# A change to a kernel

A Trainium2 kernel in raw Bass. Each change is traced through the code before it is run; then its result is given, and at the end why.

## The inputs

From the reference program:

~~~python
kernel_name = 'mk_macaron_d1_jaxref_r8_326379'
_drawn_inputs = setup_inputs
def setup_inputs(seed: int=0):
    np.random.seed(seed)
    _w = jnp.asarray
    def _L0_attn_setup():
        import jax, jax.numpy as jnp
        import numpy as np
        H = 16
        G = 4
        MAX_POS = 128
        key = jax.random.key(seed)
        ks = jax.random.split(key, 6)
        B, T, D = (8, 128, 128)
        hd = D // H
        s = 0.02
        return {'x': jax.random.normal(ks[0], (B, T, D), jnp.float32), 'Wq': jax.random.normal(ks[1], (D, D), jnp.float32) * s, 'Wk': jax.random.normal(ks[2], (hd * G, D), jnp.float32) * s, 'Wv': jax.random.normal(ks[3], (hd * G, D), jnp.float32) * s, 'Wo': jax.random.normal(ks[4], (D, D), jnp.float32) * s, 'E': jax.random.normal(ks[5], (2 * MAX_POS - 1, hd), jnp.float32) * s}
    _L0_attn_in = _L0_attn_setup()
    def _L0_ffn_setup():
        import jax, jax.numpy as jnp
        import numpy as np
        D_MODEL = 128
        M = 64
        INNER = 16
        key = jax.random.key(seed)
        ks = jax.random.split(key, 9)
        def init(k, shape, fan_in):
            bound = 1.0 / np.sqrt(fan_in)
            return jax.random.uniform(k, shape, jnp.float32, -bound, bound)
        x = jax.random.normal(ks[0], (16, 512, D_MODEL), dtype=jnp.float32)
        Win = init(ks[1], (D_MODEL, M), D_MODEL)
        bin_ = init(ks[2], (M,), D_MODEL)
        W1 = init(ks[3], (M, INNER), 1)
        b1 = init(ks[4], (M, INNER), 1)
        W2 = init(ks[5], (M, INNER), INNER)
        b2 = init(ks[6], (M,), INNER)
        Wout = init(ks[7], (M, D_MODEL), M)
        bout = init(ks[8], (D_MODEL,), M)
        return {'x': x, 'Win': Win, 'bin_': bin_, 'W1': W1, 'b1': b1, 'W2': W2, 'b2': b2, 'Wout': Wout, 'bout': bout}
    _L0_ffn_in = _L0_ffn_setup()
    _d = {'L0_attn_x': _L0_attn_in['x'], 'L0_attn_Wq': _L0_attn_in['Wq'], 'L0_attn_Wk': _L0_attn_in['Wk'], 'L0_attn_Wv': _L0_attn_in['Wv'], 'L0_attn_Wo': _L0_attn_in['Wo'], 'L0_attn_E': _L0_attn_in['E'], 'L0_ffn_Win': _L0_ffn_in['Win'], 'L0_ffn_bin_': _L0_ffn_in['bin_'], 'L0_ffn_W1': _L0_ffn_in['W1'], 'L0_ffn_b1': _L0_ffn_in['b1'], 'L0_ffn_W2': _L0_ffn_in['W2'], 'L0_ffn_b2': _L0_ffn_in['b2'], 'L0_ffn_Wout': _L0_ffn_in['Wout'], 'L0_ffn_bout': _L0_ffn_in['bout']}
    _x0 = _d['L0_attn_x']
    _d['L0_attn_x'] = jax.random.normal(jax.random.fold_in(jax.random.key(seed), 1), (2, 1024, 128), dtype=_x0.dtype)
    del _x0
    return _d
def setup_inputs(seed=0):
    import zlib
    import numpy as np
    out = dict(_drawn_inputs(seed))
    spreads = {}
    factors = {'L0_attn_Wq': 8.0,
     'L0_attn_Wk': 8.0,
     'L0_attn_Wv': 8.0,
     'L0_attn_Wo': 8.0,
     'L0_attn_E': 8.0,
     'L0_ffn_bin_': 8.0}
    for name, (base, spread) in spreads.items():
        noise = np.random.default_rng([zlib.crc32(name.encode()), seed]).standard_normal(out[name].shape)
        drawn = base * np.exp(spread * noise) if base else spread * noise
        out[name] = jnp.asarray(drawn.astype(out[name].dtype))
    for name, factor in factors.items():
        out[name] = (out[name] * factor).astype(out[name].dtype)
    return out
~~~

## The kernel

This version passes the check below. Parts that the changes do not touch are left out, as marked.

~~~python
from contextlib import ExitStack
import concourse.bass as bass
from concourse import mybir
F32 = mybir.dt.float32
BF16 = mybir.dt.bfloat16
ALU = mybir.AluOpType
ACT = mybir.ActivationFunctionType
AX_X = mybir.AxisListType.X
P = 128
B, T, D = 2, 1024, 128
H, G, HD = 16, 4, 8
REACH = 127
NE = 2 * REACH + 1
M, INNER = 64, 16
EPS = 1e-5
NT = B * T // P
QT = T // P
UNITS = B * H // 2
SETS = 4
BANK = 512
WIN = 3 * P
QEW = 256
# ... lines 23 to 29 left out
PE_UNITS, ACT_UNITS = 8, 4
OWN_UNITS = INNER - PE_UNITS - ACT_UNITS
# ... lines 32 to 35 left out
Q_LEAD = 20
Q_FIRST = QT + QT // 2
# ... lines 38 to 42 left out
def wait(eng, sem, value):
    if isinstance(value, int) and value <= 0:
        return
    eng.wait_ge(sem, value)
# ... lines 47 to 56 left out
def ahead(at, lead):
    return at[0], at[1] + lead
def slot_no(at, times=1, plus=0):
    return at[0] * (BODY * times) + (at[1] * times + plus)
def unit_no(at, times=1, plus=0):
# ... lines 62 to 68 left out
def within(static, lead, count=SLOTS):
    return static is None or 0 <= static + lead < count
def macaron_attention(nc, x, w_rows, w_channels, E_t, e_masks, k_shift, b_out, out):
    with ExitStack() as ctx:
        def sb(name, shape, dt):
            return ctx.enter_context(nc.sbuf_tensor(name, shape, dt))
        def sem(name):
            return ctx.enter_context(nc.semaphore(name))
        q_parts = nc.dram_tensor("q_parts", [2 * UNITS, QD, T], BF16, kind="Internal").ap()
        k_parts = nc.dram_tensor("k_parts", [B, 2 * G, 3 * HD, T], BF16, kind="Internal").ap()
        qe_dram = nc.dram_tensor("qe_dram", [SETS * 2, SLOT], F32, kind="Internal").ap()
        ps = ctx.enter_context(nc.psum_tensor("ps", [P, 8, BANK], F32))
        MISC, OUT_BANK, T_BANK, S_BANK = 0, 1, 2, 4
        ident = sb("ident", [P, P], F32)
        x1 = sb("x1", [P, NT, D], F32)
        attn = sb("attn", [P, QT, B * D], F32)
        v_all = sb("v_all", [P, B, G, QT, 32], F32)
        w_row = sb("w_row", [P, M + D + 3 * G * HD + D], F32)
        at_q, at_k, at_v, at_o = M, M + D, M + D + 2 * G * HD, M + D + 3 * G * HD
        win, wq, wk = w_row[:, 0:M], w_row[:, at_q:at_k], w_row[:, at_k:at_v]
        wv, wo = w_row[:, at_v:at_o], w_row[:, at_o:at_o + D]
        w_chan = sb("w_chan", [P, 3 * INNER + 2 + D], F32)
        bin_c, w1_c, b1_c = w_chan[:, 0:1], w_chan[:, 1:1 + INNER], w_chan[:, 1 + INNER:1 + 2 * INNER]
        w2_c = w_chan[:, 1 + 2 * INNER:1 + 3 * INNER]
        b2_c, wout = w_chan[:, 1 + 3 * INNER:2 + 3 * INNER], w_chan[:, 2 + 3 * INNER:]
        kshift = sb("kshift", [2 * G * HD, 1], F32)
        bout = sb("bout", [P, D], F32)
# ... lines 96 to 99 left out
        bias = sb("bias", [P, SETS, 2, QT, WIN], F32)
        q_set = sb("q_set", [P, SETS, 2, T], BF16)
# ... lines 102 to 116 left out
        def part(cols, dt=F32):
            words = cols if dt == F32 else cols // 2
# ... lines 119 to 150 stand in the diff
        channels_loaded = sem("channels_loaded")
        e_loaded = sem("e_loaded")
# ... lines 153 to 158 left out
        diag_ready = sem("diag_ready")
        bout_halved = sem("bout_halved")
        e_step = sem("e_step")
        e_ready = sem("e_ready")
        pads_written = sem("pads_written")
        stats_ready = sem("stats_ready")
        mean_ready = sem("mean_ready")
        var_ready = sem("var_ready")
        rstd_ready = sem("rstd_ready")
        xn_ready = sem("xn_ready")
        xnt_in_psum = sem("xnt_in_psum")
        xnt_by_act = sem("xnt_by_act")
        xnt_by_dve = sem("xnt_by_dve")
# ... lines 172 to 178 stand in the diff
        own_step = sem("own_step")
        g_step = sem("g_step")
        g_ready = sem("g_ready")
        y_in_psum = sem("y_in_psum")
        x_new = sem("x_new")
        q_in_psum = sem("q_in_psum")
        k_in_psum = sem("k_in_psum")
        v_in_psum = sem("v_in_psum")
        q_scaled = sem("q_scaled")
        k_shifted = sem("k_shifted")
        q_split_step = sem("q_split_step")
        k_split_step = sem("k_split_step")
        v_cleared = sem("v_cleared")
        v_ready = sem("v_ready")
        q_stored = sem("q_stored")
        k_stored = sem("k_stored")
# ... lines 195 to 197 left out
        qe_staged = sem("qe_staged")
# ... lines 199 to 217 left out
        at_in_psum = sem("at_in_psum")
        at_by_act = sem("at_by_act")
        at_by_dve = sem("at_by_dve")
        proj_in_psum = sem("proj_in_psum")
        x2_ready = sem("x2_ready")
        out_stored = sem("out_stored")
        pool_passed = sem("pool_passed")
        sp_passed = sem("sp_passed")
# ... lines 226 to 240 stand in the diff
            sp.wait_ge(q_cleared, 1)
            sp.dma_start(q_parts[:, 3 * HD:QD, :].rearrange("u r t -> u (r t)"),
                         q_set[0:2 * UNITS, :, :, :].rearrange("p s h t -> p (s h t)")[:, 0:3 * T]
                         ).then_inc(pads_written, 16)
            def store_q(b):
# ... lines 246 to 257 stand in the diff
                for h in range(2):
                    for i, r in enumerate((0, 3, 5)):
                        times = Q_PART.count(i)
                        end = QD if i == 2 else HD * i + HD
                        src = one(q_parts.rearrange("(u h) r t -> u h r t", h=2)[:, h, HD * i:end, :], u)
                        rows = HB * h + HD * r
                        if times > 1:
                            src = src.rearrange("(o d) t -> o d t", o=1).broadcast_to([times, HD, T])
                        sp.dma_start(q_set[rows:rows + times * (end - HD * i), s, h, :], src).then_inc(q_loaded[s], 16)
# ... lines 267 to 298 left out
            def load_skewed(u, s, h):
                sp.wait_ge(qe_stored[h], 16 * u + 16)
                hold(sp, sp_passed)
                wait(sp, st_ready, 4 * QT * (u - SETS + 1))
                hold(sp, sp_passed)
                z = 2 * s + h
                src = bass.AP(qe_dram.tensor, z * SLOT + P - 1, [[QEW - 1, P], [P * QEW, QT], [1, WIN]])
                sp.dma_start(bias[:, s, h, :, :], src).then_inc(bias_loaded[h], 16)
# ... lines 307 to 326 left out
            sp.wait_ge(k_ones, 1)
            store_q(0)
            sp.wait_ge(q_stored, 48)
            sp.wait_ge(pads_written, 48)
            load_q(0, 0)
            store_k(0)
# ... lines 333 to 348 stand in the diff
                step(i, i % SETS, i, (i + 3) // 2)
            with sp.Fori(0, LOOPS) as turn:
                for j in range(SETS):
                    step(turn * SETS + (1 + j), (1 + j) % SETS, None, turn * 2 + (2 + j // 2))
            for i in range(1 + LOOPS * SETS, UNITS):
# ... lines 354 to 360 stand in the diff
            pool.memset(ident[:], 0.0).then_inc(ident_zero, 1)
            pool.wait_ge(ident_zero, 1)
            pool.affine_select(out=ident[:], in_=ident[:], compare_op=ALU.not_equal, fill=1.0, base=0,
                               pattern=[[-1, P]], channel_multiplier=1).then_inc(ident_ready, 1)
# ... lines 365 to 395 stand in the diff
                hold(pool, pool_passed)
                pool.tensor_copy(q_last[:, h, :], qe_stage[:, h, :, NE - 1:NE].rearrange("p t o -> p (t o)")
# ... lines 398 to 422 left out
            with pool.Fori(0, LOOPS) as turn:
                for j in range(SETS):
                    step(turn * SETS + (1 + j), (1 + j) % SETS, None)
            for i in range(1 + LOOPS * SETS, UNITS):
# ... lines 427 to 482 stand in the diff
                        act.wait_ge(st_ready, slot_no(at, 4, t + 1))
                        if t == 0:
# ... lines 485 to 540 stand in the diff
                        dve.wait_ge(g_step, 2 * n)
# ... lines 542 to 573 stand in the diff
            dve.tensor_scalar(e_rel, e_rev, e_rev[:, 0:1], None, ALU.subtract).then_inc(e_step, 1)
            dve.wait_ge(e_step, 2)
            dve.tensor_copy(e_part[:, 0, :], e_rel).then_inc(e_step, 1)
            dve.wait_ge(e_step, 3)
            dve.tensor_tensor(e_rest, e_rel, e_part[:, 0, :], ALU.subtract).then_inc(e_step, 1)
            dve.wait_ge(e_step, 4)
            dve.tensor_copy(e_part[:, 1, :], e_rest).then_inc(e_step, 1)
            dve.wait_ge(e_step, 5)
            dve.tensor_tensor(e_part[:, 2, :], e_rest, e_part[:, 1, :], ALU.subtract).then_inc(e_step, 1)
            dve.wait_ge(e_step, 6)
            dve.tensor_scalar(e_rows[:], e_part[:, 0, :], e_mask[:, 0:1], None, ALU.mult).then_inc(e_ready, 1)
            for i in (1, 2):
# ... lines 586 to 614 stand in the diff
                s, tile = set_of(at), 2 * key_tile(at) + which
                h, qt, par = tile // QT, tile % QT, s % 2
                near = len(near_tiles(qt)) * P
                first = (near_tiles(qt)[0] - qt + 1) * P
                base = S_BANK + 2 * which
                cols = ps[:, base:base + 2, :].rearrange("p b n -> p (b n)")
                if qt == 0:
                    dve.wait_ge(bias_ready, unit_no(at, 2, h + 1))
                dve.wait_ge(scores_ready, slot_no(at, 2, which + 1))
                wait(dve, near_done, slot_no(at, 2, which - 1))
# ... lines 625 to 664 left out
            def slot(at, static):
# ... lines 666 to 674 left out
                if key_tile(at) == 1 and within(static, -QT):
                    normalise(ahead(at, -QT))
                if within(static, S_LEAD):
                    score_max(s_at, 1)
# ... lines 679 to 753 stand in the diff
                s, tile = set_of(at), 2 * key_tile(at) + which
                h, qt = tile // QT, tile % QT
                near = near_tiles(qt)
                order = near + [kt for kt in range(QT) if kt not in near]
                wait(pe, near_done, slot_no(at, 2, which - 1))
                wait(pe, far_done, slot_no(at, 2, which - 1))
# ... lines 760 to 814 left out
            def slot(at, static):
# ... lines 816 to 831 left out
                if within(static, Q_LEAD) and (static is None or static + Q_LEAD >= Q_FIRST):
                    if (kt == QT - M_LEAD + 1 and within(static, M_LEAD)) or static == -M_LEAD:
                        pe.wait_ge(max_step, unit_no(ahead(at, M_LEAD), 5, 1))
                    if kt == 2 and within(static, -QT):
                        pe.wait_ge(attn_ready, unit_no(ahead(at, -QT), 2, 4))
# ... lines 837 to 844 left out
                if kt == 1 and within(static, -QT):
                    misc_free(at, static, True)
                    outputs_to_rows(ahead(at, -QT))
                if within(static, 0):
# ... lines 849 to 873 stand in the diff
    import concourse.bacc as bacc
# ... lines 875 to 877 left out
    win, wq, wk, wv, wo = (np.asarray(L0_ffn_Win), np.asarray(L0_attn_Wq).T, np.asarray(L0_attn_Wk).T,
# ... lines 879 to 896 left out
    for name, a in arrays.items():
        a = np.ascontiguousarray(a)
        feeds[f"in_{name}"] = a
        args.append(nc.dram_tensor(f"in_{name}", a.shape, my.dt.from_np(a.dtype), kind="ExternalInput").ap())
    args.append(nc.dram_tensor("out", [B * T, D], F32, kind="ExternalOutput").ap())
# ... lines 902 to 904 left out
~~~

## The check

Each version is built for the chip and then run in the instruction-level simulator with its race detector on. The run must end, and the outputs must be finite and agree with the reference within bounds. A version can fail by a data race, a semaphore race, a deadlock, NaN or inf, wrong values, a read of memory that it has not written, or a refusal by the build. The simulator fills memory that was never written with NaN and refuses most reads of bytes that still belong to an earlier tile.

## Change 1, to the kernel above

~~~diff
--- before.py
+++ after.py
@@ -119,32 +119,36 @@
             v = room[:, used[0]:used[0] + words]
             used[0] += words
             return v if dt == F32 else v.bitcast(dt)
+        def tiles(cols=QT * D):
+            return part(cols).rearrange("p (t d) -> p t d", d=D)
         w2_diag = part(PE_UNITS * P).rearrange("p (j n) -> p j n", j=PE_UNITS)
-        x_in = part(NT * D).rearrange("p (t d) -> p t d", t=NT)
-        xn = part(NT * D).rearrange("p (t d) -> p t d", t=NT)
-        xn_t = part(NT * D)
-        x_biased = part(NT * D).rearrange("p (t d) -> p t d", t=NT)
-        s_t = part(T)
-        hidden = part(4 * T).rearrange("p (j t) -> p j t", j=4)
+        x_in, xn, xn_t, x_biased = [tiles()], [tiles()], [part(T)], [tiles()]
+        hidden = part(4 * BANK).rearrange("p (j t) -> p j t", j=4)
+        s_t = part(T).rearrange("p (b t) -> p b t", b=B)
+        hidden_dve = part(ACT_UNITS * BANK).rearrange("p (j t) -> p j t", j=ACT_UNITS)
+        hidden_own, h_pre = part(BANK), part(BANK)
+        g_sum = part(T).rearrange("p (b t) -> p b t", b=B)
+        g_t = part(T).rearrange("p (b t) -> p b t", b=B)
         stats = part(NT * 6).rearrange("p (t s) -> p t s", t=NT)
         mean_var = part(NT * 2).rearrange("p (t s) -> p t s", t=NT)
         var_eps = part(NT)
         rstd = part(NT)
-        hidden_flat = hidden.rearrange("p j t -> p (j t)")
-        q_rest = part(NT * D)
-        k_rest = hidden_flat[0:2 * G * HD, 0:NT * D]
-        q32 = hidden_flat[:, NT * D:2 * NT * D]
-        k32 = x_biased.rearrange("p t d -> p (t d)")[0:2 * G * HD, :]
-        q_split = part(3 * NT * D, BF16).rearrange("p (s t) -> p s t", s=3)
-        k_split_full = part(3 * NT * D, BF16)
-        k_split = k_split_full[0:2 * G * HD, :].rearrange("p (s t) -> p s t", s=3)
-        q_split_words = q_split.rearrange("p s t -> p (s t)").bitcast(F32)
-        hidden_dve = q_split_words[:, 0:2 * T].rearrange("p (j t) -> p j t", j=2)
-        hidden_own = q_split_words[:, 2 * T:3 * T]
-        k_split_words = k_split_full.bitcast(F32)
-        h_pre, g_sum, g_t = (k_split_words[:, T * i:T * i + T] for i in range(3))
-        e_rev, e_rel, e_rest, e_low = part(QEW), part(QEW), part(QEW), part(QEW)
-        e_part = part(3 * QEW, BF16).rearrange("p (s w) -> p s w", s=3)
+        e_rev = part(QEW)
+        q_split, k_split = [], []
+        for b in range(B):
+            if b == 1:
+                for room_of_b in (x_in, xn, x_biased):
+                    room_of_b.append(tiles())
+                xn_t.append(part(T))
+            q_split.append(part(3 * T, BF16).rearrange("p (s t) -> p s t", s=3))
+            k_split.append(part(3 * T, BF16)[0:2 * G * HD, :].rearrange("p (s t) -> p s t", s=3))
+        e_room = q_split[1].rearrange("p s t -> p (s t)").bitcast(F32)
+        e_rel, e_rest = e_room[:, 0:QEW], e_room[:, QEW:2 * QEW]
+        e_part = e_room[:, 2 * QEW:4 * QEW].bitcast(BF16)[:, 0:3 * QEW].rearrange("p (s w) -> p s w", s=3)
+        q32 = [v.rearrange("p t d -> p (t d)") for v in xn]
+        q_rest = [v.rearrange("p t d -> p (t d)") for v in x_in]
+        k32 = [v.rearrange("p t d -> p (t d)")[0:2 * G * HD, :] for v in x_biased]
+        k_rest = [v[0:2 * G * HD, :] for v in xn_t]
         assert used[0] <= SETS * 2 * QT * WIN
         x_loaded = [sem(f"x_loaded{c}") for c in range(2)]
         rows_loaded = sem("rows_loaded")
@@ -172,7 +176,6 @@
         x_biased_ready = sem("x_biased_ready")
         s_in_psum = sem("s_in_psum")
         s_by_act = sem("s_by_act")
-        s_by_dve = sem("s_by_dve")
         h_by_act = sem("h_by_act")
         h_used = sem("h_used")
         h_for_dve = sem("h_for_dve")
@@ -226,15 +229,19 @@
         x_dram = x.rearrange("(t p) d -> p t d", p=P)
         out_dram = out.rearrange("(t p) d -> p t d", p=P)
         Q_LOADS, KV_LOADS = 6, 7
+        def bank(b, i):
+            return 4 * b + i
+        def flat(v):
+            return v.rearrange("p t d -> p (t d)")
         block = ctx.enter_context(nc.Block())
         def near_tiles(qt):
             return [kt for kt in (qt - 1, qt, qt + 1) if 0 <= kt < QT]
-        def qe_bank(n):
+        def bank_of_qe(n):
             return OUT_BANK if n is not None and n < Q_FIRST and n % 2 else MISC
         @block.sync
         def _(sp):
             for c in range(2):
-                sp.dma_start(x_in[:, 8 * c:8 * c + 8, :], x_dram[:, 8 * c:8 * c + 8, :]).then_inc(x_loaded[c], 16)
+                sp.dma_start(x_in[c], x_dram[:, 8 * c:8 * c + 8, :]).then_inc(x_loaded[c], 16)
             sp.wait_ge(consts_ready, 2)
             sp.dma_start(qe_dram[:, 0:P], zeros[:]).then_inc(pads_written, 16)
             sp.dma_start(qe_dram[:, SLOT - P:SLOT], zeros[:]).then_inc(pads_written, 16)
@@ -246,12 +253,12 @@
                 sp.wait_ge(q_split_step, 5 * b + 5)
                 for i in range(3):
                     dst = q_parts[b * H:(b + 1) * H, HD * i:HD * i + HD, :]
-                    sp.dma_start(dst, q_split[:, i, b * T:(b + 1) * T]).then_inc(q_stored, 16)
+                    sp.dma_start(dst, q_split[b][:, i, :]).then_inc(q_stored, 16)
             def store_k(b):
                 sp.wait_ge(k_split_step, 5 * b + 5)
                 for i in range(3):
                     dst = k_parts[b, :, HD * i:HD * i + HD, :]
-                    sp.dma_start(dst, k_split[:, i, b * T:(b + 1) * T]).then_inc(k_stored, 16)
+                    sp.dma_start(dst, k_split[b][:, i, :]).then_inc(k_stored, 16)
             def load_q(u, s):
                 wait(sp, pv_done, QT * (u - SETS) + QT)
                 hold(sp, sp_passed)
@@ -333,16 +340,17 @@
             load_q(1, 1)
             store_qe(0, 0, 0)
             sp.wait_ge(k_stored, 48)
-            sp.wait_ge(v_ready, NT)
+            sp.wait_ge(v_ready, QT)
             load_kv(0, 0)
             store_qe(0, 0, 1)
             load_skewed(0, 0, 0)
             load_skewed(0, 0, 1)
             store_qe(1, 1, 0)
             load_kv(0, 1)
+            load_skewed(1, 1, 0)
             store_q(1)
             store_k(1)
-            load_skewed(1, 1, 0)
+            sp.wait_ge(v_ready, NT)
             sp.wait_ge(q_stored, 96)
             sp.wait_ge(k_stored, 96)
             for i in range(-1, 1):
@@ -354,7 +362,7 @@
                 step(i, i % SETS, i, (i + 3) // 2)
             for c in range(4):
                 sp.wait_ge(x_new, 4 + c + 1)
-                sp.dma_start(out_dram[:, 4 * c:4 * c + 4, :], xn[:, 4 * c:4 * c + 4, :]).then_inc(out_stored, 16)
+                sp.dma_start(out_dram[:, 4 * c:4 * c + 4, :], xn[c // 2][:, 4 * (c % 2):4 * (c % 2) + 4, :]).then_inc(out_stored, 16)
             sp.wait_ge(out_stored, 64)
         @block.gpsimd
         def _(pool):
@@ -365,31 +373,34 @@
             pool.memset(minus_half[:], -0.5).then_inc(consts_ready, 1)
             pool.memset(zeros[:], 0.0).then_inc(consts_ready, 1)
             pool.wait_ge(consts_ready, 2)
-            def rstd_of(f):
-                for c in range(4):
-                    cols = slice(4 * c, 4 * c + 4)
-                    pool.wait_ge(var_ready, 4 * f + c + 1)
+            def rstd_of(r):
+                for c in range(2):
+                    cols = slice(QT * (r % B) + 4 * c, QT * (r % B) + 4 * c + 4)
+                    pool.wait_ge(var_ready, 2 * r + c + 1)
                     pool.tensor_tensor(rstd[:, cols], var_eps[:, cols], minus_half[:, cols], ALU.pow
                                        ).then_inc(rstd_ready, 1)
             def diagonals():
                 for j in range(PE_UNITS):
                     pool.tensor_scalar(w2_diag[:, j, :], ident[:], w2_c[:, j:j + 1], None, ALU.mult).then_inc(diag_ready, 1)
-            def x_biased_of(src):
-                bout_all = bout[:].rearrange("p (o d) -> p o d", o=1).broadcast_to([P, NT, D])
-                pool.tensor_tensor(x_biased, src, bout_all, ALU.add).then_inc(x_biased_ready, 1)
+            def x_biased_of(b, src):
+                bout_all = bout[:].rearrange("p (o d) -> p o d", o=1).broadcast_to([P, QT, D])
+                pool.tensor_tensor(x_biased[b], src, bout_all, ALU.add).then_inc(x_biased_ready, 1)
             rstd_of(0)
+            rstd_of(1)
             pool.wait_ge(channels_loaded, 16)
             pool.wait_ge(ident_ready, 1)
             diagonals()
             pool.wait_ge(bout_loaded, 16)
             pool.tensor_scalar(bout[:], bout[:], 0.5, None, ALU.mult).then_inc(bout_halved, 1)
             pool.wait_ge(bout_halved, 1)
-            x_biased_of(x_in)
+            for b in range(B):
+                x_biased_of(b, x_in[b])
             pool.memset(v_all[:], 0.0).then_inc(v_cleared, 1)
             pool.wait_ge(v_cleared, 1)
             pool.memset(v_all[:, :, :, :, HD:HD + 1], 1.0).then_inc(v_cleared, 1)
+            rstd_of(2)
             pool.memset(k_set[:], 1.0).then_inc(k_ones, 1)
-            rstd_of(1)
+            rstd_of(3)
             def keep_last(u, h):
                 pool.wait_ge(qe_staged, 8 * u + 4 * h + 4)
                 wait(pool, bias_fixing, 2 * (2 * (u - 1) + h + 1))
@@ -427,56 +438,65 @@
                 step(i, i % SETS, i)
             pool.wait_ge(st_ready, 4 * QT * (UNITS - SETS + 1))
             diagonals()
-            rstd_of(2)
-            x_biased_of(x1[:])
+            for b in range(B):
+                rstd_of(4 + b)
+            for b in range(B):
+                x_biased_of(b, x1[:, QT * b:QT * b + QT, :])
         @block.scalar
         def _(act):
-            def xn_t_copy(f):
-                for c in (0, 2):
-                    act.wait_ge(xnt_in_psum, 4 * f + c + 1)
-                    act.copy(xn_t[:, c * BANK:(c + 1) * BANK], ps[:, c, :]).then_inc(xnt_by_act, 1)
-            def ffn(f):
-                act.wait_ge(s_in_psum, f + 1)
-                act.activation(s_t[:, 0:BANK], ps[:, 4, :], ACT.Identity, bias=bin_c).then_inc(s_by_act, 1)
-                act.wait_ge(s_by_act, f + 1)
-                act.wait_ge(s_by_dve, f + 1)
+            def xn_t_copy(r):
+                b = r % B
+                act.wait_ge(xnt_in_psum, 2 * r + 1)
+                act.copy(xn_t[b][:, 0:BANK], ps[:, bank(b, 0), :]).then_inc(xnt_by_act, 1)
+            def s_copy(r):
+                act.wait_ge(s_in_psum, r + 1)
+                act.activation(s_t[:, r % B, :], ps[:, bank(r % B, 2), :], ACT.Identity, bias=bin_c).then_inc(s_by_act, 1)
+            def relus(r):
+                act.wait_ge(s_by_act, r + 1)
                 for j in ACT_ORDER:
                     if j < PE_UNITS:
-                        if PE_UNITS * f + j >= 4:
-                            act.wait_ge(h_used, PE_UNITS * f + j - 3)
+                        if PE_UNITS * r + j >= 4:
+                            act.wait_ge(h_used, PE_UNITS * r + j - 3)
                         dst, done = hidden[:, j % 4, :], h_by_act
                     else:
-                        n = ACT_UNITS * f + j - PE_UNITS
-                        if n >= 2:
-                            act.wait_ge(g_step, 2 * (n - 1))
-                        dst, done = hidden_dve[:, j % 2, :], h_for_dve
-                    act.activation(dst, s_t, ACT.Relu, bias=b1_c[:, j:j + 1], scale=w1_c[:, j:j + 1]).then_inc(done, 1)
+                        n = ACT_UNITS * r + j - PE_UNITS
+                        if n >= ACT_UNITS:
+                            act.wait_ge(g_step, 2 * (n - ACT_UNITS + 1))
+                        dst, done = hidden_dve[:, j % ACT_UNITS, :], h_for_dve
+                    act.activation(dst, s_t[:, r % B, :], ACT.Relu, bias=b1_c[:, j:j + 1],
+                                   scale=w1_c[:, j:j + 1]).then_inc(done, 1)
+            def projected(b):
+                for c in range(2):
+                    act.wait_ge(q_in_psum, 2 * b + c + 1)
+                    act.mul(q32[b][:, c * BANK:(c + 1) * BANK], ps[:, bank(b, 2 + c), :], (1.0 / HD) ** 0.5
+                            ).then_inc(q_scaled, 1)
+                for c in range(2):
+                    act.wait_ge(k_in_psum, 2 * b + c + 1)
+                    act.activation(k32[b][:, c * BANK:(c + 1) * BANK], ps[0:2 * G * HD, bank(b, c), :], ACT.Identity,
+                                   bias=kshift[:, 0:1]).then_inc(k_shifted, 1)
             act.dma_start(w_row[:], w_rows).then_inc(rows_loaded, 16)
             act.dma_start(w_chan[:], w_channels).then_inc(channels_loaded, 16)
             act.dma_start(bout[:], b_out.partition_broadcast(P)).then_inc(bout_loaded, 16)
             act.dma_start(e_rev[:, 0:NE], E_t).then_inc(e_loaded, 16)
             act.dma_start(e_mask[:], e_masks).then_inc(e_loaded, 16)
             act.dma_start(kshift[:], k_shift).then_inc(e_loaded, 16)
+            xn_t_copy(0)
             act.wait_ge(channels_loaded, 16)
-            xn_t_copy(0)
-            ffn(0)
+            s_copy(0)
             xn_t_copy(1)
+            s_copy(1)
+            relus(0)
+            relus(1)
+            xn_t_copy(2)
             act.wait_ge(e_loaded, 48)
-            for b in range(B):
-                for c in (2 * b, 2 * b + 1):
-                    act.wait_ge(q_in_psum, c + 1)
-                    act.mul(q32[:, c * BANK:(c + 1) * BANK], ps[:, c, :], (1.0 / HD) ** 0.5).then_inc(q_scaled, 1)
-                for c in (2 * b, 2 * b + 1):
-                    act.wait_ge(k_in_psum, c + 1)
-                    act.activation(k32[:, c * BANK:(c + 1) * BANK], ps[0:2 * G * HD, 4 + c, :], ACT.Identity,
-                                   bias=kshift[:, 0:1]).then_inc(k_shifted, 1)
-            def stage_qe(at, bank):
+            projected(0)
+            def stage_qe(at, qe_bank):
                 h, pair = key_tile(at) // 4, key_tile(at) % 4
                 act.wait_ge(qe_in_psum, slot_no(at, 1, 1))
                 wait(act, qe_stored[h], unit_no(at, 16))
                 wait(act, q_last_ready, unit_no(at, 2, h - 1))
                 act.copy(qe_stage[:, h, 2 * pair:2 * pair + 2, :].rearrange("p t w -> p (t w)"),
-                         ps[:, bank, :]).then_inc(qe_staged, 1)
+                         ps[:, qe_bank, :]).then_inc(qe_staged, 1)
             def slot(at, static):
                 for t in range(4):
                     if within(static, 0):
@@ -485,56 +505,64 @@
                             wait(act, pv_done, slot_no(at, 1, -1))
                         act.activation(probs[:, 4 * (at[1] % 2) + t, :], ps[:, T_BANK + t % 2, :],
                                        ACT.Exp).then_inc(exp_done, 1)
-                    if t == 1 and within(static, Q_LEAD):
-                        stage_qe(ahead(at, Q_LEAD), qe_bank(None if static is None else static + Q_LEAD))
+                    if t == 1 and within(static, Q_LEAD) and (static is None or static + Q_LEAD >= Q_FIRST):
+                        stage_qe(ahead(at, Q_LEAD), MISC)
+            for n in range(QT):
+                stage_qe((0, n), bank_of_qe(n))
+            xn_t_copy(3)
+            projected(1)
+            for n in range(QT, Q_FIRST):
+                stage_qe((0, n), bank_of_qe(n))
             over_slots(act, slot)
-            for c in (0, 2):
-                act.wait_ge(at_in_psum, c + 1)
-                act.copy(xn_t[:, c * BANK:(c + 1) * BANK], ps[:, c, :]).then_inc(at_by_act, 1)
-            xn_t_copy(2)
-            ffn(1)
+            for b in range(B):
+                act.wait_ge(at_in_psum, 2 * b + 1)
+                act.copy(xn_t[b][:, 0:BANK], ps[:, bank(b, 0), :]).then_inc(at_by_act, 1)
+            for r in (4, 5):
+                xn_t_copy(r)
+                s_copy(r - 2)
+            relus(2)
+            relus(3)
         @block.vector
         def _(dve):
             dve.memset(o_recip[:], 1.0).then_inc(attn_ready, 2)
             dve.memset(q_set[:], 0.0).then_inc(q_cleared, 1)
-            def layer_norm(f, src):
-                arrived = x_loaded if f == 0 else (x_new if f == 1 else x2_ready)
+            def layer_norm(r, src):
+                f, b = r // B, r % B
                 def statistics(c):
-                    if f == 0 and c % 2 == 0:
-                        dve.wait_ge(arrived[c // 2], 16)
+                    if f == 0 and c == 0:
+                        dve.wait_ge(x_loaded[b], 16)
                     if f > 0:
-                        dve.wait_ge(arrived, c + 1)
+                        dve.wait_ge(x_new if f == 1 else x2_ready, 2 * b + c + 1)
                     for t in range(4 * c, 4 * c + 4):
-                        dve.bn_stats(stats[:, t, :], src[:, t, :]).then_inc(stats_ready, 1)
+                        dve.bn_stats(stats[:, QT * b + t, :], src[:, t, :]).then_inc(stats_ready, 1)
                 statistics(0)
-                for c in range(4):
-                    if c < 3:
-                        statistics(c + 1)
+                for c in range(2):
+                    if c == 0:
+                        statistics(1)
                     for t in range(4 * c, 4 * c + 4):
-                        dve.wait_ge(stats_ready, NT * f + t + 1)
-                        dve.bn_aggr(mean_var[:, t, :], stats[:, t, :]).then_inc(mean_ready, 1)
-                    dve.wait_ge(mean_ready, NT * f + 4 * c + 4)
-                    dve.tensor_scalar(var_eps[:, 4 * c:4 * c + 4],
-                                      mean_var[:, 4 * c:4 * c + 4, 1:2].rearrange("p t o -> p (t o)"), EPS, None,
+                        dve.wait_ge(stats_ready, QT * r + t + 1)
+                        dve.bn_aggr(mean_var[:, QT * b + t, :], stats[:, QT * b + t, :]).then_inc(mean_ready, 1)
+                    cols = slice(QT * b + 4 * c, QT * b + 4 * c + 4)
+                    dve.wait_ge(mean_ready, QT * r + 4 * c + 4)
+                    dve.tensor_scalar(var_eps[:, cols], mean_var[:, cols, 1:2].rearrange("p t o -> p (t o)"), EPS, None,
                                       ALU.add).then_inc(var_ready, 1)
-                for t in range(NT):
+                for t in range(QT):
                     if t % 4 == 0:
-                        dve.wait_ge(rstd_ready, 4 * f + t // 4 + 1)
-                    dve.tensor_scalar(xn[:, t, :], src[:, t, :], mean_var[:, t, 0:1], rstd[:, t:t + 1],
-                                      ALU.subtract, ALU.mult).then_inc(xn_ready, 1)
-                for c in (1, 3):
-                    dve.wait_ge(xnt_in_psum, 4 * f + c + 1)
-                    dve.tensor_copy(xn_t[:, c * BANK:(c + 1) * BANK], ps[:, c, :]).then_inc(xnt_by_dve, 1)
-            def ffn(f, dst):
-                dve.wait_ge(s_in_psum, f + 1)
-                dve.tensor_scalar(s_t[:, BANK:T], ps[:, 5, :], bin_c, None, ALU.add).then_inc(s_by_dve, 1)
-                dve.wait_ge(s_by_act, f + 1)
-                dve.wait_ge(s_by_dve, f + 1)
+                        dve.wait_ge(rstd_ready, 2 * r + t // 4 + 1)
+                    dve.tensor_scalar(xn[b][:, t, :], src[:, t, :], mean_var[:, QT * b + t, 0:1],
+                                      rstd[:, QT * b + t:QT * b + t + 1], ALU.subtract, ALU.mult).then_inc(xn_ready, 1)
+            def xn_t_copy(r):
+                b = r % B
+                dve.wait_ge(xnt_in_psum, 2 * r + 2)
+                dve.tensor_copy(xn_t[b][:, BANK:T], ps[:, bank(b, 1), :]).then_inc(xnt_by_dve, 1)
+            def hidden_sum(r):
+                b = r % B
+                dve.wait_ge(s_by_act, r + 1)
                 for i in range(OWN_UNITS):
-                    j, n = PE_UNITS + ACT_UNITS + i, OWN_UNITS * f + i
+                    j, n = PE_UNITS + ACT_UNITS + i, OWN_UNITS * r + i
                     if n:
                         dve.wait_ge(own_step, 2 * n)
-                    dve.tensor_scalar(h_pre, s_t, w1_c[:, j:j + 1], b1_c[:, j:j + 1], ALU.mult,
+                    dve.tensor_scalar(h_pre, s_t[:, b, :], w1_c[:, j:j + 1], b1_c[:, j:j + 1], ALU.mult,
                                       ALU.add).then_inc(own_step, 1)
                     dve.wait_ge(own_step, 2 * n + 1)
                     if n:
@@ -542,32 +570,59 @@
                     dve.tensor_scalar(hidden_own, h_pre, 0.0, None, ALU.max).then_inc(own_step, 1)
                     dve.wait_ge(own_step, 2 * n + 2)
                     if i == 0:
-                        dve.tensor_scalar(g_sum, hidden_own, w2_c[:, j:j + 1], None, ALU.mult).then_inc(g_step, 1)
+                        if r >= B:
+                            dve.wait_ge(g_ready, r - 1)
+                        dve.tensor_scalar(g_sum[:, b, :], hidden_own, w2_c[:, j:j + 1], None, ALU.mult).then_inc(g_step, 1)
                     else:
-                        dve.scalar_tensor_tensor(out=g_sum, in0=hidden_own, scalar=w2_c[:, j:j + 1], in1=g_sum,
-                                                 op0=ALU.mult, op1=ALU.add).then_inc(g_step, 1)
+                        dve.scalar_tensor_tensor(out=g_sum[:, b, :], in0=hidden_own, scalar=w2_c[:, j:j + 1],
+                                                 in1=g_sum[:, b, :], op0=ALU.mult, op1=ALU.add).then_inc(g_step, 1)
                     j = PE_UNITS + i
                     dve.wait_ge(h_for_dve, n + 1)
                     dve.wait_ge(g_step, 2 * n + 1)
-                    dve.scalar_tensor_tensor(out=g_sum, in0=hidden_dve[:, j % 2, :], scalar=w2_c[:, j:j + 1], in1=g_sum,
-                                             op0=ALU.mult, op1=ALU.add).then_inc(g_step, 1)
-                dve.wait_ge(h_used, PE_UNITS * (f + 1))
-                dve.wait_ge(g_step, 2 * OWN_UNITS * (f + 1))
+                    dve.scalar_tensor_tensor(out=g_sum[:, b, :], in0=hidden_dve[:, j % ACT_UNITS, :], scalar=w2_c[:, j:j + 1],
+                                             in1=g_sum[:, b, :], op0=ALU.mult, op1=ALU.add).then_inc(g_step, 1)
+            def g_total(r):
+                b = r % B
+                dve.wait_ge(h_used, PE_UNITS * (r + 1))
+                dve.wait_ge(g_step, 2 * OWN_UNITS * (r + 1))
+                dve.scalar_tensor_tensor(out=g_t[:, b, :], in0=ps[:, bank(b, 3), :], scalar=b2_c, in1=g_sum[:, b, :],
+                                         op0=ALU.add, op1=ALU.add).then_inc(g_ready, 1)
+            def residual(r, dst):
+                b = r % B
+                dve.wait_ge(x_biased_ready, r + 1)
                 for c in range(2):
-                    cols = slice(c * BANK, (c + 1) * BANK)
-                    dve.scalar_tensor_tensor(out=g_t[:, cols], in0=ps[:, 6 + c, :], scalar=b2_c, in1=g_sum[:, cols],
-                                             op0=ALU.add, op1=ALU.add).then_inc(g_ready, 1)
-                dve.wait_ge(x_biased_ready, f + 1)
-                for c in range(4):
-                    dve.wait_ge(y_in_psum, 4 * f + c + 1)
-                    dve.scalar_tensor_tensor(out=dst[:, 4 * c:4 * c + 4, :].rearrange("p t d -> p (t d)"),
-                                             in0=ps[:, c, :], scalar=0.5,
-                                             in1=x_biased[:, 4 * c:4 * c + 4, :].rearrange("p t d -> p (t d)"),
+                    dve.wait_ge(y_in_psum, 2 * r + c + 1)
+                    dve.scalar_tensor_tensor(out=flat(dst[:, 4 * c:4 * c + 4, :]), in0=ps[:, bank(b, c), :], scalar=0.5,
+                                             in1=flat(x_biased[b][:, 4 * c:4 * c + 4, :]),
                                              op0=ALU.mult, op1=ALU.add).then_inc(x_new, 1)
-            layer_norm(0, x_in)
+            def split(parts, value, rest, b, step):
+                dve.tensor_copy(parts[b][:, 0, :], value[b]).then_inc(step, 1)
+                dve.wait_ge(step, 5 * b + 1)
+                dve.tensor_tensor(rest[b], value[b], parts[b][:, 0, :], ALU.subtract).then_inc(step, 1)
+                dve.wait_ge(step, 5 * b + 2)
+                dve.tensor_copy(parts[b][:, 1, :], rest[b]).then_inc(step, 1)
+                dve.wait_ge(step, 5 * b + 3)
+                dve.tensor_tensor(value[b], rest[b], parts[b][:, 1, :], ALU.subtract).then_inc(step, 1)
+                dve.wait_ge(step, 5 * b + 4)
+                dve.tensor_copy(parts[b][:, 2, :], value[b]).then_inc(step, 1)
+            def place_v(b):
+                dve.wait_ge(v_in_psum, b + 1)
+                dve.wait_ge(v_cleared, 2)
+                for t in range(QT):
+                    dve.tensor_copy(v_all[:, b, :, t, 0:HD],
+                                    ps[:, bank(b, 2), 32 * t:32 * t + 32].rearrange("p (g d) -> p g d", g=G)
+                                    ).then_inc(v_ready, 1)
+            x1_of = [x1[:, QT * b:QT * b + QT, :] for b in range(B)]
+            layer_norm(0, x_in[0])
+            layer_norm(1, x_in[1])
+            xn_t_copy(0)
+            xn_t_copy(1)
             dve.wait_ge(channels_loaded, 16)
-            ffn(0, x1)
-            layer_norm(1, x1)
+            hidden_sum(0)
+            g_total(0)
+            residual(0, x1_of[0])
+            layer_norm(2, x1_of[0])
+            xn_t_copy(2)
             dve.wait_ge(e_loaded, 48)
             dve.tensor_copy(e_rev[:, NE:QEW], e_rev[:, NE - 1:NE]).then_inc(e_step, 1)
             dve.wait_ge(e_step, 1)
@@ -586,29 +641,19 @@
                 dve.wait_ge(e_ready, i)
                 dve.scalar_tensor_tensor(out=e_rows[:], in0=e_part[:, i, :], scalar=e_mask[:, i:i + 1], in1=e_rows[:],
                                          op0=ALU.mult, op1=ALU.add).then_inc(e_ready, 1)
-            def split(parts, value, rest, b, step):
-                cols = slice(b * T, (b + 1) * T)
-                dve.tensor_copy(parts[:, 0, cols], value[:, cols]).then_inc(step, 1)
-                dve.wait_ge(step, 5 * b + 1)
-                dve.tensor_tensor(rest[:, cols], value[:, cols], parts[:, 0, cols], ALU.subtract).then_inc(step, 1)
-                dve.wait_ge(step, 5 * b + 2)
-                dve.tensor_copy(parts[:, 1, cols], rest[:, cols]).then_inc(step, 1)
-                dve.wait_ge(step, 5 * b + 3)
-                dve.tensor_tensor(value[:, cols], rest[:, cols], parts[:, 1, cols], ALU.subtract).then_inc(step, 1)
-                dve.wait_ge(step, 5 * b + 4)
-                dve.tensor_copy(parts[:, 2, cols], value[:, cols]).then_inc(step, 1)
             dve.wait_ge(q_scaled, 2)
             split(q_split, q32, q_rest, 0, q_split_step)
+            hidden_sum(1)
+            g_total(1)
+            place_v(0)
             dve.wait_ge(k_shifted, 2)
             split(k_split, k32, k_rest, 0, k_split_step)
-            dve.wait_ge(v_in_psum, 1)
-            dve.wait_ge(v_cleared, 2)
-            for t in range(NT):
-                dve.tensor_copy(v_all[:, t // QT, :, t % QT, 0:HD],
-                                ps[:, MISC, 32 * t:32 * t + 32].rearrange("p (g d) -> p g d", g=G)
-                                ).then_inc(v_ready, 1)
+            residual(1, x1_of[1])
+            layer_norm(3, x1_of[1])
+            xn_t_copy(3)
             dve.wait_ge(q_scaled, 4)
             split(q_split, q32, q_rest, 1, q_split_step)
+            place_v(1)
             dve.wait_ge(k_shifted, 4)
             split(k_split, k32, k_rest, 1, k_split_step)
             def score_max(at, which):
@@ -679,75 +724,90 @@
                     if key_tile(s_at) == QT - 1:
                         unit_max(s_at)
             over_slots(dve, slot)
-            for c in (1, 3):
-                dve.wait_ge(at_in_psum, c + 1)
-                dve.tensor_copy(xn_t[:, c * BANK:(c + 1) * BANK], ps[:, c, :]).then_inc(at_by_dve, 1)
-            for c in range(4):
-                dve.wait_ge(proj_in_psum, c + 1)
-                cols = x1[:, 4 * c:4 * c + 4, :].rearrange("p t d -> p (t d)")
-                dve.tensor_tensor(cols, ps[:, 4 + c, :], cols, ALU.add).then_inc(x2_ready, 1)
-            layer_norm(2, x1[:])
-            ffn(1, xn)
+            for b in range(B):
+                dve.wait_ge(at_in_psum, 2 * b + 2)
+                dve.tensor_copy(xn_t[b][:, BANK:T], ps[:, bank(b, 1), :]).then_inc(at_by_dve, 1)
+            for b in range(B):
+                for c in range(2):
+                    dve.wait_ge(proj_in_psum, 2 * b + c + 1)
+                    cols = flat(x1_of[b][:, 4 * c:4 * c + 4, :])
+                    dve.tensor_tensor(cols, ps[:, bank(b, 2 + c), :], cols, ALU.add).then_inc(x2_ready, 1)
+                layer_norm(4 + b, x1_of[b])
+            xn_t_copy(4)
+            xn_t_copy(5)
+            hidden_sum(2)
+            g_total(2)
+            hidden_sum(3)
+            residual(2, xn[0])
+            g_total(3)
+            residual(3, xn[1])
         @block.tensor
         def _(pe):
-            def transposes(f):
-                for c in range(4):
+            def transposes(r):
+                b = r % B
+                for c in range(2):
                     for t in range(4 * c, 4 * c + 4):
-                        pe.wait_ge(xn_ready, NT * f + t + 1)
-                        last = pe.transpose(ps[:, c, P * (t % 4):P * (t % 4) + P], xn[:, t, :], ident[:])
+                        pe.wait_ge(xn_ready, QT * r + t + 1)
+                        last = pe.transpose(ps[:, bank(b, c), P * (t % 4):P * (t % 4) + P], xn[b][:, t, :], ident[:])
                     last.then_inc(xnt_in_psum, 1)
-                pe.wait_ge(xnt_by_act, 2 * f + 2)
-                pe.wait_ge(xnt_by_dve, 2 * f + 2)
-            def ffn(f):
-                for b in range(B):
-                    for c in range(2):
-                        cols = slice(b * T + c * BANK, b * T + (c + 1) * BANK)
-                        last = pe.matmul(ps[M * b:M * b + M, 4 + c, :], win, xn_t[:, cols], start=True, stop=True)
+            def bottleneck(r):
+                b = r % B
+                pe.wait_ge(xnt_by_act, r // B * B + b + 1 if r < B else r + B + 1)
+                pe.wait_ge(xnt_by_dve, r // B * B + b + 1 if r < B else r + B + 1)
+                for h in range(2):
+                    last = pe.matmul(ps[M * h:M * h + M, bank(b, 2), :], win, xn_t[b][:, h * BANK:(h + 1) * BANK],
+                                     start=True, stop=True)
                 last.then_inc(s_in_psum, 1)
-                pe.wait_ge(diag_ready, PE_UNITS * (f + 1))
+            def hidden_sum(r):
                 for j in range(PE_UNITS):
-                    pe.wait_ge(h_by_act, PE_UNITS * f + j + 1)
-                    for c in range(2):
-                        last = pe.matmul(ps[:, 6 + c, :], w2_diag[:, j, :], hidden[:, j % 4, c * BANK:(c + 1) * BANK],
-                                         start=(j == 0), stop=(j == PE_UNITS - 1))
-                    last.then_inc(h_used, 1)
-                pe.wait_ge(g_ready, 2 * f + 2)
-                for t in range(NT):
-                    rows = slice(M * (t // QT), M * (t // QT) + M)
-                    last = pe.matmul(ps[:, t // 4, P * (t % 4):P * (t % 4) + P],
-                                     g_t[rows, P * (t % QT):P * (t % QT) + P], wout[rows, :], start=True, stop=True)
+                    pe.wait_ge(diag_ready, PE_UNITS * (r // B) + j + 1)
+                    pe.wait_ge(h_by_act, PE_UNITS * r + j + 1)
+                    pe.matmul(ps[:, bank(r % B, 3), :], w2_diag[:, j, :], hidden[:, j % 4, :],
+                              start=(j == 0), stop=(j == PE_UNITS - 1)).then_inc(h_used, 1)
+            def widen(r):
+                b = r % B
+                pe.wait_ge(g_ready, r + 1)
+                for t in range(QT):
+                    rows = slice(M * (t // 4), M * (t // 4) + M)
+                    last = pe.matmul(ps[:, bank(b, t // 4), P * (t % 4):P * (t % 4) + P],
+                                     g_t[rows, b, P * (t % 4):P * (t % 4) + P], wout[rows, :], start=True, stop=True)
                     if t % 4 == 3:
                         last.then_inc(y_in_psum, 1)
+            def project(b):
+                pe.wait_ge(xnt_by_act, B + b + 1)
+                pe.wait_ge(xnt_by_dve, B + b + 1)
+                for c in range(2):
+                    pe.matmul(ps[:, bank(b, 2 + c), :], wq, xn_t[b][:, c * BANK:(c + 1) * BANK],
+                              start=True, stop=True).then_inc(q_in_psum, 1)
+                for c in range(2):
+                    pe.matmul(ps[0:2 * G * HD, bank(b, c), :], wk, xn_t[b][:, c * BANK:(c + 1) * BANK],
+                              start=True, stop=True).then_inc(k_in_psum, 1)
+                pe.wait_ge(q_scaled, 2 * b + 1)
+                for t in range(QT):
+                    last = pe.matmul(ps[:, bank(b, 2), 32 * t:32 * t + 32], xn_t[b][:, P * t:P * t + P], wv,
+                                     start=True, stop=True)
+                last.then_inc(v_in_psum, 1)
             pe.wait_ge(ident_ready, 1)
             transposes(0)
             pe.wait_ge(rows_loaded, 16)
+            bottleneck(0)
+            transposes(1)
+            bottleneck(1)
+            hidden_sum(0)
             pe.wait_ge(channels_loaded, 16)
-            ffn(0)
-            pe.wait_ge(x_new, 4)
-            transposes(1)
-            for b in range(B):
-                for c in (2 * b, 2 * b + 1):
-                    cols = slice(c * BANK, (c + 1) * BANK)
-                    pe.matmul(ps[:, c, :], wq, xn_t[:, cols], start=True, stop=True).then_inc(q_in_psum, 1)
-                for c in (2 * b, 2 * b + 1):
-                    cols = slice(c * BANK, (c + 1) * BANK)
-                    pe.matmul(ps[0:2 * G * HD, 4 + c, :], wk, xn_t[:, cols], start=True, stop=True).then_inc(k_in_psum, 1)
-            pe.wait_ge(q_scaled, 1)
-            for t in range(NT):
-                last = pe.matmul(ps[:, MISC, 32 * t:32 * t + 32], xn_t[:, P * t:P * t + P], wv, start=True, stop=True)
-            last.then_inc(v_in_psum, 1)
-            pe.wait_ge(q_scaled, 4)
-            pe.wait_ge(k_shifted, 4)
-            pe.wait_ge(v_ready, NT)
-            pe.wait_ge(e_ready, 3)
-            def qe(at, bank):
+            widen(0)
+            hidden_sum(1)
+            transposes(2)
+            project(0)
+            widen(1)
+            def qe(at, qe_bank):
                 s, h, pair = set_of(at), key_tile(at) // 4, key_tile(at) % 4
                 if key_tile(at) == 0:
                     pe.wait_ge(q_loaded[s], loads_of(at, Q_LOADS))
-                wait(pe, qe_staged, slot_no(at) if bank == MISC else slot_no(at, 1, -1))
+                wait(pe, qe_staged, slot_no(at) if qe_bank == MISC else slot_no(at, 1, -1))
                 for i in range(2):
                     qt = 2 * pair + i
-                    last = pe.matmul(ps[:, bank, QEW * i:QEW * i + QEW], q_set[:, s, h, P * qt:P * qt + P],
+                    last = pe.matmul(ps[:, qe_bank, QEW * i:QEW * i + QEW], q_set[:, s, h, P * qt:P * qt + P],
                                      e_rows[:], start=True, stop=True)
                 last.then_inc(qe_in_psum, 1)
             def scores(at, which):
@@ -849,25 +909,41 @@
                     exponents(at, 3)
                 if within(static, S_LEAD):
                     scores(s_at, 1)
-            for n in range(Q_FIRST):
-                qe((0, n), qe_bank(n))
+            pe.wait_ge(q_scaled, 2)
+            pe.wait_ge(k_shifted, 2)
+            pe.wait_ge(e_ready, 3)
+            for n in range(QT):
+                qe((0, n), bank_of_qe(n))
+            transposes(3)
+            project(1)
+            for n in range(QT, Q_FIRST):
+                qe((0, n), bank_of_qe(n))
+            pe.wait_ge(q_scaled, 4)
+            pe.wait_ge(k_shifted, 4)
+            pe.wait_ge(v_ready, NT)
             over_slots(pe, slot)
             pe.wait_ge(attn_ready, 2 * UNITS + 2)
-            for c in range(4):
-                for t in range(4 * c, 4 * c + 4):
-                    b, qt = t // QT, t % QT
-                    last = pe.transpose(ps[:, c, P * (t % 4):P * (t % 4) + P],
+            for b in range(B):
+                for qt in range(QT):
+                    last = pe.transpose(ps[:, bank(b, qt // 4), P * (qt % 4):P * (qt % 4) + P],
                                         attn[:, qt, b * D:b * D + D], ident[:])
-                last.then_inc(at_in_psum, 1)
-            pe.wait_ge(at_by_act, 2)
-            pe.wait_ge(at_by_dve, 2)
-            for t in range(NT):
-                last = pe.matmul(ps[:, 4 + t // 4, P * (t % 4):P * (t % 4) + P], xn_t[:, P * t:P * t + P], wo,
-                                 start=True, stop=True)
-                if t % 4 == 3:
-                    last.then_inc(proj_in_psum, 1)
-            transposes(2)
-            ffn(1)
+                    if qt % 4 == 3:
+                        last.then_inc(at_in_psum, 1)
+            for b in range(B):
+                pe.wait_ge(at_by_act, b + 1)
+                pe.wait_ge(at_by_dve, b + 1)
+                for t in range(QT):
+                    last = pe.matmul(ps[:, bank(b, 2 + t // 4), P * (t % 4):P * (t % 4) + P],
+                                     xn_t[b][:, P * t:P * t + P], wo, start=True, stop=True)
+                    if t % 4 == 3:
+                        last.then_inc(proj_in_psum, 1)
+            for b in range(B):
+                transposes(4 + b)
+                bottleneck(2 + b)
+            hidden_sum(2)
+            widen(2)
+            hidden_sum(3)
+            widen(3)
 def kernel(L0_attn_x, L0_attn_Wq, L0_attn_Wk, L0_attn_Wv, L0_attn_Wo, L0_attn_E, L0_ffn_Win, L0_ffn_bin_,
            L0_ffn_W1, L0_ffn_b1, L0_ffn_W2, L0_ffn_b2, L0_ffn_Wout, L0_ffn_bout):
     import numpy as np
~~~

### Trace

1. Hunks in order.
 - Buffers: `x_in, xn, xn_t, x_biased`, the q/k scratch and splits become per-batch lists; `hidden`, `hidden_dve` and `h_pre` shrink to 512 columns; `e_rel/e_rest/e_part` alias `q_split[1]`.
 - Semaphores: `s_by_dve` is dropped.
 - Helpers: `bank(b,i)=4b+i` and `flat` are added; `qe_bank` becomes `bank_of_qe`.
 - SP: input, store and output slices; `v_ready` wait split into QT then NT; `load_skewed(1,1,0)` moved ahead of `store_q(1)`.
 - Pool: `rstd_of(r)` and `x_biased_of(b,..)` per round.
 - ACT, DVE, PE: feed-forward, norms and projections run per round r (b = r % 2); qe 0..11 are staged ahead of the slots; the tail is per batch.

2. Space in `room`, in words.
 - `w2_diag` 0-1024, `x_in[0]` -2048, `xn[0]` -3072, `xn_t[0]` -4096, `x_biased[0]` -5120.
 - `hidden` -7168, `s_t` -8192, `hidden_dve` -10240, `hidden_own` -10752, `h_pre` -11264, `g_sum` -12288, `g_t` -13312.
 - stats to rstd -13472, `e_rev` -13728, `q_split[0]` -15264, `k_split[0]` -16800.
 - batch 1: `x_in` -17824, `xn` -18848, `x_biased` -19872, `xn_t` -20896, `q_split` -22432, `k_split` -23968.
 The assert allows 4·2·8·384 = 24576, so it holds. The definition of `room` is left out; the bound equals the size of `bias`, so the aliasing is checked as if `room` were `bias`.

3. Does an early `load_skewed` overwrite live scratch? Slot (s,h) covers 3072 words from 3072·(2s+h). (0,0),(0,1),(1,0) cover 0-9216: `w2_diag`, batch 0 rooms, `hidden`, `s_t`, half of `hidden_dve`. SP first passed `k_split_step` 5 in `store_k(0)`; on DVE that follows `hidden_sum(1)`, `g_total(1)` and the q split. `qe_stored[0]` additionally needs PE qe(0..3), issued after `hidden_sum(1)`, `project(0)` and `widen(1)`. So all those readers are finished. Stats, rstd and batch 1 lie at 13312 and above, in sets 2 and 3. Their printed loads come in `step`, after `q_stored` 96, `k_stored` 96 and `v_ready` NT. Those waits close it.

4. Aliases. `q32[0]`=`xn[0]` is written by ACT after `q_in_psum`, behind PE transposes(2). `q_rest[0]`=`x_in[0]`: Pool read it for `x_biased`, and `residual(0)` waited `x_biased_ready` 1. `k32[0]`=`x_biased[0]`: `residual(0)` finished before layer_norm(2), via `x_new`. `k_rest[0]`=`xn_t[0]`: the V matmuls read it last, and `place_v(0)` waits `v_in_psum` 1 before the k split. For b=1, `place_v(1)` likewise precedes the k split. `e_room` has 1536 words and uses 896; E preparation precedes the q split of batch 1 on DVE, with its `e_step` and `e_ready` waits retained.

5. Counts. `xnt_by_act` and `xnt_by_dve` rise once per round, r=0..5. `bottleneck` waits 1, 2, then r+B+1 = 5, 6; `project` waits 3, 4. `var_ready` and `rstd_ready` use 2r+c+1 up to 12. `stats_ready` uses 8r+t+1. `x_new`: layer_norm(2) waits 1,2, layer_norm(3) waits 3,4, SP waits 5..8. All agree with increments from a single engine. `diag_ready` 8·(r//2)+j+1 reaches 16.

6. Feed-forward cycle? ACT `relus(1)` precedes `projected(0)`, while DVE `hidden_sum(1)` follows `q_scaled` 2. The four `hidden_dve` slots decide: n=4..7 wait `g_step` 2,4,6,8, all produced by DVE `hidden_sum(0)`. The `hidden` slots need only PE `hidden_sum(1)`, which precedes transposes(2). Thus ACT gets through, `project(0)` runs, `q_scaled` reaches 2, DVE produces `g_ready` 2, and `widen(1)` proceeds. No cycle there.

7. SP cycle? `store_qe(1,1,0)` needs qe 8..11, behind transposes(3) and project(1). Those need DVE `residual(1)` and layer_norm(3), Pool `rstd_of(3)`, and ACT `projected(1)`; none waits for `store_q(1)`. ACT staging n=8 needs `qe_stored[0]` 16, already issued, and `q_last_ready` 2·1+0-1 = 1 from `keep_last(0,0)` on Pool. Pool reaches it after round 3. `load_q(1,1)` was issued earlier, so qe(8) can meet `q_loaded`. The bodies of `load_kv` and `step` are left out; the two early `load_kv` calls also preceded the batch 1 stores before the change.

8. PSUM, early. project(0): q into banks 2,3; k into 0,1; V into bank 2 after `q_scaled` 1. Bank 2's former `s` was read by ACT before `xnt_by_act` 3; bank 3's sum was read before `g_ready` 1. Batch 1 does the same in 6,7,4,5 and V in 6 after `q_scaled` 3. qe uses banks 0 and 1 after `k_shifted` 2. Scores and T_BANK start after `k_shifted` 4, `q_scaled` 4 and `v_ready` NT. The Trainium skill's PSUM page makes any two engines in one bank and quadrant a collision; each handover above has a completion wait.

9. Partition halves. `bottleneck` writes partitions 0-63 and 64-127 of one bank: separate quadrants, so the two start flags do not clear each other, as the same PSUM page states. `widen` with rows 0-63 fills bank(b,0) and rows 64-127 fills bank(b,1), so different row tiles target different banks. t=0..3 and 4..7 select the two 512-token halves correctly. `g_t` and `wout` use the same rows.

10. qe staging. bank 0 for even n, bank 1 for odd n below 12; even n waits `qe_staged` n, odd waits n-1, which covers n-2. ACT stages 0..7, then 8..11, matching PE order. Slots then start at n=12 in MISC under the same condition as PE's. The PE slot's qe call is in lines left out, so whether it uses the renamed helper cannot be checked.

11. Tail. Attention transposes fill 0,1,4,5; projections 2,3,6,7 after `at_by_*`. `bottleneck(2)` reuses bank 2 after layer_norm(4), hence after `x2_ready`; bank 6 follows layer_norm(5). DVE finishes layer_norm(5) before `xn_t_copy(4)`; PE can supply its projection inputs because both projections precede transposes(4). `g_total(2)` precedes DVE `hidden_sum(3)`, so PE `widen(2)` unblocks `hidden_sum(3)`. `residual(2)` later reads banks 0,1, untouched by PE meanwhile. Pool writes `x_biased` after `rstd_of(5)`, whose `var_ready` 12 implies the complete `x1`.

12. First reads. `bin_c` on ACT follows `channels_loaded`; `wout` in `widen(0)` follows PE's wait; `hidden_sum(0)` before that wait reads only `w2_diag` and `hidden`, guarded by `diag_ready` and `h_by_act`. `v_cleared` 2 guards `place_v`. k reads only partitions 0-63, the ones written.

13. Weighing: no printed fault remains. The riskiest access is `load_skewed(1,1,0)` before batch 1 is stored; its words 6144-9216 are dead by `k_split_step` 5 and the qe chain. Remaining doubt lies in the omitted bodies. The forecast is a pass.

Verdict before the run: it passes the check (chance of passing: 82 in 100).

### Result

The version passed the check.

## Why change 1 passed

A near version deadlocked:

~~~text
DeadlockException: Deadlock detected!
simulate(): machine quiescent with 18 timeline(s) still parked — deadlock:
  core 0 I-1113: parked on SemWait { wait: SyncWait { sync_type: semaphore, id: 131, ant_name: Some("g_step"), wait_mode: sem_ge_imm, wait_value: Some(10), wait_reg: None }, receive_overhead_ns: 8 }
  core 0 I-2599: parked on SemWait { wait: SyncWait { sync_type: semaphore, id: 121, ant_name: Some("xnt_in_psum"), wait_mode: sem_ge_imm, wait_value: Some(6), wait_reg: None }, receive_overhead_ns: 7 }
[cut]
~~~

From that version to this one (the hunks that bear on the fault; 4 others are left out):

~~~diff
--- before.py
+++ after.py
@@ -126,5 +126,5 @@
         hidden = part(4 * BANK).rearrange("p (j t) -> p j t", j=4)
         s_t = part(T).rearrange("p (b t) -> p b t", b=B)
-        hidden_dve = part(2 * BANK).rearrange("p (j t) -> p j t", j=2)
+        hidden_dve = part(ACT_UNITS * BANK).rearrange("p (j t) -> p j t", j=ACT_UNITS)
         hidden_own, h_pre = part(BANK), part(BANK)
         g_sum = part(T).rearrange("p (b t) -> p b t", b=B)
@@ -459,7 +461,7 @@
                     else:
                         n = ACT_UNITS * r + j - PE_UNITS
-                        if n >= 2:
-                            act.wait_ge(g_step, 2 * (n - 1))
-                        dst, done = hidden_dve[:, j % 2, :], h_for_dve
+                        if n >= ACT_UNITS:
+                            act.wait_ge(g_step, 2 * (n - ACT_UNITS + 1))
+                        dst, done = hidden_dve[:, j % ACT_UNITS, :], h_for_dve
                     act.activation(dst, s_t[:, r % B, :], ACT.Relu, bias=b1_c[:, j:j + 1],
                                    scale=w1_c[:, j:j + 1]).then_inc(done, 1)
@@ -578,5 +580,5 @@
                     dve.wait_ge(h_for_dve, n + 1)
                     dve.wait_ge(g_step, 2 * n + 1)
-                    dve.scalar_tensor_tensor(out=g_sum[:, b, :], in0=hidden_dve[:, j % 2, :], scalar=w2_c[:, j:j + 1],
+                    dve.scalar_tensor_tensor(out=g_sum[:, b, :], in0=hidden_dve[:, j % ACT_UNITS, :], scalar=w2_c[:, j:j + 1],
                                              in1=g_sum[:, b, :], op0=ALU.mult, op1=ALU.add).then_inc(g_step, 1)
             def g_total(r):
@@ -626,7 +624,4 @@
             layer_norm(2, x1_of[0])
             xn_t_copy(2)
-            hidden_sum(1)
-            g_total(1)
-            projected(0)
             dve.wait_ge(e_loaded, 48)
             dve.tensor_copy(e_rev[:, NE:QEW], e_rev[:, NE - 1:NE]).then_inc(e_step, 1)
@@ -647,8 +642,19 @@
                 dve.scalar_tensor_tensor(out=e_rows[:], in0=e_part[:, i, :], scalar=e_mask[:, i:i + 1], in1=e_rows[:],
                                          op0=ALU.mult, op1=ALU.add).then_inc(e_ready, 1)
+            dve.wait_ge(q_scaled, 2)
+            split(q_split, q32, q_rest, 0, q_split_step)
+            hidden_sum(1)
+            g_total(1)
+            place_v(0)
+            dve.wait_ge(k_shifted, 2)
+            split(k_split, k32, k_rest, 0, k_split_step)
             residual(1, x1_of[1])
             layer_norm(3, x1_of[1])
             xn_t_copy(3)
-            projected(1)
+            dve.wait_ge(q_scaled, 4)
+            split(q_split, q32, q_rest, 1, q_split_step)
+            place_v(1)
+            dve.wait_ge(k_shifted, 4)
+            split(k_split, k32, k_rest, 1, k_split_step)
             def score_max(at, which):
                 s, tile = set_of(at), 2 * key_tile(at) + which
~~~

The riskiest point is the ACT/DVE/PE order in round 1. ACT runs `relus(1)` early, but DVE reaches `hidden_sum(1)` only after `xn_t_copy(2)` and, now, after `q_scaled` 2.

`hidden_sum(0)` leaves `g_step` at 2·4 = 8. With `hidden_dve` four tiles deep, `n` = 4..7 waits `g_step` `2 * (n - ACT_UNITS + 1)`: 2, 4, 6, 8. All four are met before DVE blocks. ACT therefore finishes `relus(1)`, PE finishes `hidden_sum(1)` and issues `transposes(2)`, and `projected(0)` later supplies `q_scaled`.

The near version had two tiles and waited `2 * (n - 1)`: 6, 8, 10, 12. The message shows `g_step` 10 parked, which is `n` = 6; only `hidden_sum(1)` can bring it. It also shows `xnt_in_psum` 6, which is DVE's `xn_t_copy(2)` standing ahead of `hidden_sum(1)`. PE issues `transposes(2)` only after its own `hidden_sum(1)`, likely parked on `h_by_act` for a unit later in `ACT_ORDER`; that wait is cut from the message and the order is left out.

The deciding rule comes from the code: each engine's queue is in order, so a buffer's reuse wait must not need work queued behind another engine's wait that in turn needs, directly or through a third engine, work behind that reuse wait. Four tiles alone under the near version's DVE order: not run.

On a chip. No chip run of this version is shown, and a pass in the simulator leaves that open.

The trace in hindsight. Step 6 decided it: it computed 2, 4, 6, 8 for `n` = 4..7 and saw that `hidden_sum(0)` supplies them all, exactly what the near version lacked. 

Step 13 named `load_skewed(1,1,0)` as the riskiest access; the near run broke instead at the reuse wait of step 6. Steps 2 and 3 took `room` to be `bias`, whose definition is left out. Step 7 rested on the unseen bodies of `load_kv` and `step`, and step 10 on PE's unseen `qe` call; the pass settles those doubts for the simulator.

To carry over. When an engine's rounds are reordered to run ahead of their consumer, compute every buffer-reuse wait for the early round and check that increments issued ahead of any wait of the consumer that needs, directly or through another engine, work behind that reuse wait can meet it. Here that meant four tiles of `hidden_dve`, not two.
